# A change to a kernel

A Trainium2 kernel in raw Bass for eight cores. Each change is traced through the code before it is run; then its result is given, and at the end why.

## The inputs

From the reference program:

~~~python
kernel_name = 'mk_macaron_d1_jaxref_4096_92d49c'
def setup_inputs(seed: int = 0):
    np.random.seed(seed)
    _w = jnp.asarray
    def _L0_attn_setup():
        import jax, jax.numpy as jnp
        import numpy as np
        BH = 32
        BW = 32
        key = jax.random.key(seed)
        k1, k2, k3, k4 = jax.random.split(key, 4)
        B, S, K, N = (2, 2048, 4096, 4096)
        data = jax.random.normal(k1, (B, S, K), dtype=jnp.float32)
        weight = jax.random.normal(k2, (N, K), dtype=jnp.float32) * 0.02
        bias = jax.random.normal(k3, (N,), dtype=jnp.float32) * 0.02
        Nb, Kb = (N // BH, K // BW)
        block_on = jax.random.uniform(k4, (Nb, Kb)) < 0.3
        mask = jnp.repeat(jnp.repeat(block_on, BH, axis=0), BW, axis=1).astype(jnp.int32)
        return {'data': data, 'mask': mask, 'weight': weight, 'bias': bias}
    _L0_attn_in = _L0_attn_setup()
    def _L0_ffn_setup():
        import jax, jax.numpy as jnp
        import numpy as np
        HIDDEN = 4096
        INTER = 11008
        B, S = (4, 2048)
        def _qlinear(x, w_int8, scale):
            w = w_int8.astype(jnp.float32) * scale[:, None]
            return jnp.einsum('bsh,oh->bso', x, w)
        key = jax.random.key(seed)
        kx, kg, ku, kd, ksg, ksu, ksd = jax.random.split(key, 7)
        x = jax.random.normal(kx, (B, S, HIDDEN), dtype=jnp.float32)
        w_gate = jax.random.randint(kg, (INTER, HIDDEN), -128, 128, dtype=jnp.int32).astype(jnp.int8)
        w_up = jax.random.randint(ku, (INTER, HIDDEN), -128, 128, dtype=jnp.int32).astype(jnp.int8)
        w_down = jax.random.randint(kd, (HIDDEN, INTER), -128, 128, dtype=jnp.int32).astype(jnp.int8)
        s_gate = jax.random.uniform(ksg, (INTER,), dtype=jnp.float32, minval=0.5, maxval=1.5) * 0.01
        s_up = jax.random.uniform(ksu, (INTER,), dtype=jnp.float32, minval=0.5, maxval=1.5) * 0.01
        s_down = jax.random.uniform(ksd, (HIDDEN,), dtype=jnp.float32, minval=0.5, maxval=1.5) * 0.01
        return {'x': x, 'w_gate': w_gate, 's_gate': s_gate, 'w_up': w_up, 's_up': s_up, 'w_down': w_down, 's_down': s_down}
    _L0_ffn_in = _L0_ffn_setup()
    _d = {
        "L0_attn_data": _L0_attn_in["data"],
        "L0_attn_mask": _L0_attn_in["mask"],
        "L0_attn_weight": _L0_attn_in["weight"],
        "L0_attn_bias": _L0_attn_in["bias"],
        "L0_ffn_w_gate": _L0_ffn_in["w_gate"],
        "L0_ffn_s_gate": _L0_ffn_in["s_gate"],
        "L0_ffn_w_up": _L0_ffn_in["w_up"],
        "L0_ffn_s_up": _L0_ffn_in["s_up"],
        "L0_ffn_w_down": _L0_ffn_in["w_down"],
        "L0_ffn_s_down": _L0_ffn_in["s_down"],
    }
    _x0 = _d["L0_attn_data"]
    _d["L0_attn_data"] = jax.random.normal(jax.random.fold_in(jax.random.key(seed), 1), (2, 4096, 4096), dtype=_x0.dtype)
    del _x0
    return _d
~~~

## The kernel

This version passes the check below. Parts that the changes do not touch are left out, as marked.

~~~python
import contextlib
import numpy as np
import concourse.bass as bass
import concourse.mybir as mybir
from concourse.bass_utils import run_bass_kernel_spmd
F32 = mybir.dt.float32
F16 = mybir.dt.float16
BF16 = mybir.dt.bfloat16
I8 = mybir.dt.int8
I32 = mybir.dt.int32
U8 = mybir.dt.uint8
ALU = mybir.AluOpType
AF = mybir.ActivationFunctionType
AX = mybir.AxisListType
NCORE = 8
D = 4096
TOK = 1024
TH = 512
NP = 43
NQ = 16
# ... lines 21 to 27 stand in the diff
NL = 6
JP1, JP6, JP5, JP2, JP7, JP3, JP4 = range(7)
BANK_OF = {JP4: 0, JP1: 0, JP2: 0, JP6: 1, JP7: 1, JP5: 2, JP3: 2}
OPENS = (JP4, JP1, JP6, JP5)
ORD_STD = (JP4, JP1, JP6, JP5, JP7, JP2, JP3)
ORD_LATE = (JP1, JP2, JP6, JP5, JP7, JP3, JP4)
XREG = 16384
PLACE = (0, 2, 3, 4, 5, 6, 1)
WOFF = 7 * XREG
WPAR = 7 * 4096
TOFF = WOFF + 2 * WPAR
# ... lines 39 to 43 left out
        self.k, self.kind, self.idx, self.grp = k, kind, idx, grp
# ... lines 45 to 49 left out
        self.f, self.kind, self.idx, self.chunk, self.n = f, kind, idx, chunk, n
        self.mode = mode
        self.order = ORD_LATE if mode == "late" else ORD_STD
        self.units = []
        self.first = self.last = False
        self.stats = kind == "d" and f == 0 and chunk == len(CHUNKS) - 1
        self.gp = f * NP + idx if kind == "gu" else None
        self.gs = f * (NP - 1) + idx - 1 if kind == "gu" else None
# ... lines 58 to 60 left out
    groups = []
# ... lines 62 to 66 left out
        for c, (p0, p1) in enumerate(CHUNKS):
# ... lines 68 to 81 left out
def build_nc():
    nc = bass.Bass("TRN2", target_bir_lowering=False)
    x_in = nc.dram_tensor("x", [TOK, D], F32, kind="ExternalInput").ap()
    xt_in = nc.dram_tensor("xt", [32, 2, 128, TH], F32, kind="ExternalInput").ap()
    wg = nc.dram_tensor("wg", [NP, 4, 128, 2048], I8, kind="ExternalInput").ap()
    wu = nc.dram_tensor("wu", [NP, 4, 128, 2048], I8, kind="ExternalInput").ap()
    wd = [nc.dram_tensor(f"wd{c}", [NQ, 4, 128, (p1 - p0) * 128], I8,
                         kind="ExternalInput").ap()
          for c, (p0, p1) in enumerate(CHUNKS)]
    wa = nc.dram_tensor("wa", [32, 128, 4096], F32, kind="ExternalInput").ap()
    mask = nc.dram_tensor("mask", [D, D], I32, kind="ExternalInput").ap()
    sgv_d = nc.dram_tensor("sgv", [128, 86], F32, kind="ExternalInput").ap()
    suv_d = nc.dram_tensor("suv", [128, 86], F32, kind="ExternalInput").ap()
    sdv_d = nc.dram_tensor("sdv", [128, 32], F32, kind="ExternalInput").ap()
    bia_d = nc.dram_tensor("bia", [128, 32], F32, kind="ExternalInput").ap()
    idf_d = nc.dram_tensor("idf", [128, 128], F32, kind="ExternalInput").ap()
    idh_d = nc.dram_tensor("idh", [128, 128], F16, kind="ExternalInput").ap()
    onef_d = nc.dram_tensor("onef", [128, 128], F32, kind="ExternalInput").ap()
    ind4_d = nc.dram_tensor("ind4", [128, 4], F32, kind="ExternalInput").ap()
    rbuf = nc.dram_tensor("rbuf", [32, 2, 128, TH], F32).ap()
# ... lines 102 to 107 stand in the diff
    arena_h = arena.__enter__()
    base = nc.lookup_mloc(arena_h).addr
    def sb(name, shape, dtype, off):
        return nc.alloc_sbuf_tensor_at(name, shape, dtype, offset=base + off)
    def wslot(par, s):
        return WOFF + par * WPAR + s * 4096
# ... lines 114 to 118 left out
    S1C, S4C, S5C, U2, U3 = [
        [sb(f"{n}{r}", [128, TH], F32, TOFF + r * 10240 + i * 2048) for r in range(2)]
        for i, n in enumerate(("S1C", "S4C", "S5C", "U2_", "U3_"))]
    HT = sb("HT", [128, 8 * TH], F16, TOFF + 20480)
# ... lines 123 to 136 stand in the diff
          3: [sb(f"RLB{i}", [128, 2 * TH], F32, wslot(p, s))
              for i, (p, s) in enumerate(((0, 1), (0, 2), (1, 1), (1, 2)))]}
# ... lines 139 to 142 left out
    AWOFF = [PLACE[2] * XREG + 8192, PLACE[4] * XREG, PLACE[4] * XREG + 8192,
             PLACE[1] * XREG, PLACE[1] * XREG + 8192, PLACE[2] * XREG,
# ... lines 145 to 154 stand in the diff
        co[0] += nbytes
        return t
    SGV = const("SGV", [128, 86], F32, 352)
    SUV = const("SUV", [128, 86], F32, 352)
    SDV = const("SDV", [128, 32], F32, 128)
    BIA = const("BIA", [128, 32], F32, 128)
    IDF = const("IDF", [128, 128], F32, 512)
    IDH = const("IDH", [128, 128], F16, 256)
    ONEF = const("ONEF", [128, 128], F32, 512)
    IND4 = const("IND4", [128, 4], F32, 32)
# ... lines 165 to 168 left out
    SD1 = const("SD1", [128, 8], F32, 32)
    RS1 = const("RS1", [128, 8], F32, 32)
    NB1 = const("NB1", [128, 8], F32, 32)
    SMX = const("SMX", [128, 2], F32, 32)
    SRW = const("SRW", [1, 2], F32, 32)
    SBC = const("SBC", [128, 2], F32, 32)
    SAL = const("SAL", [128, 2], F32, 32)
    assert co[0] <= 209216
    def region(r):
        return XALL[:, PLACE[r] * 8192:(PLACE[r] + 1) * 8192]
# ... lines 179 to 183 left out
    groups = make_groups()
    NG = len(groups)
    PERF = NG // 2
    units = [u for g in groups for u in g.units]
    KF = len(units) // 2
# ... lines 189 to 205 left out
    NSEQ = 8 * 48
# ... lines 207 to 212 left out
    EV = ([(nt, h) for h in range(2) for nt in range(NF)]
          + [(nt, h) for nt in range(NF, NAT - NL) for h in range(2)]
          + [(nt, h) for h in range(2) for nt in range(NAT - NL, NAT)])
    EVI = {e: i for i, e in enumerate(EV)}
    EL0, EL1 = 64 - 2 * NL, 64 - NL
    def abank(nt, h):
# ... lines 219 to 232 stand in the diff
    PERG = 7
# ... lines 234 to 236 left out
        lo = PERG * (g.idx - 2)
        return list(range(lo, min(lo + PERG, 256)))
    st = contextlib.ExitStack()
    with st:
        PS = [st.enter_context(nc.psum_tensor(f"PS{i}", [128, 512], F32))
              for i in range(8)]
        def sem(name):
            return st.enter_context(nc.semaphore(name))
        c_init = sem("c_init")
# ... lines 246 to 249 left out
        h_ld = [sem(f"h_ld{r}") for r in range(7)]
        m_ld = sem("m_ld")
        b_ld = sem("b_ld")
# ... lines 253 to 268 stand in the diff
        pe_tr = sem("pe_tr")
        pe_msk = sem("pe_msk")
        pe_stat = sem("pe_stat")
        pe_at = [sem(f"pe_at{h}") for h in range(2)]
# ... lines 273 to 280 left out
        ac_sq = sem("ac_sq")
        ac_msq = sem("ac_msq")
        ac_mean = sem("ac_mean")
        ac_std = sem("ac_std")
# ... lines 285 to 290 stand in the diff
        dv_t2 = sem("dv_t2")
        dv_t3 = sem("dv_t3")
        dv_t4 = sem("dv_t4")
        dv_s = [sem(f"dv_s{i}") for i in range(4)]
# ... lines 295 to 303 left out
        dv_as = sem("dv_as")
# ... lines 305 to 314 left out
        dv_at = sem("dv_at")
        block = st.enter_context(nc.Block())
        XORDER = [(i // 4, i % 4) for i in range(8)]
        def pre_pieces(grp):
            if grp.f or grp.kind == "gu" or grp.chunk != 1 or grp.idx == 0:
# ... lines 320 to 325 stand in the diff
        def w_cnt(u):
            return 16 * (u.k // 2 + 1)
        def pool_prog(g):
# ... lines 329 to 334 left out
            def w_load(u, quad):
                n = u.n * 128
                if u.kind == "d":
                    src = wd[u.grp.chunk][u.idx]
                else:
                    src = (wg if u.kind == "g" else wu)[u.idx]
                old = u.k - 2
                if old >= 0:
                    g.wait_ge(pe_j[(JP1, JP2, JP7, JP4)[quad]], old + 1)
                    if quad == 0:
                        g.wait_ge(dv_s[2], old + 1)
                    if quad == 1:
                        g.wait_ge(dv_s[3], old + 1)
                    if quad == 3:
                        g.wait_ge(dv_s[0], old + 1)
                if u.k == KF and quad in (0, 3):
                    g.wait_ge(dv_ap, 32)
                if u.k == KF and quad in (1, 2):
                    g.wait_ge(pe_at[1], 25)
                if u.k == KF + 1 and quad == 0:
# ... lines 355 to 360 stand in the diff
                if nt < NAW:
# ... lines 362 to 375 stand in the diff
                        a_load(nt)
                else:
                    g.wait_ge(x_ld[2], 16)
                plain_load(f, 1)
# ... lines 380 to 396 stand in the diff
                if i >= 3:
# ... lines 398 to 418 left out
            def r_load(s):
                if s % 192 >= NRT:
                    sy.wait_ge(r_st[s % NRT], 16 * (s // NRT))
                    if 128 <= s - NRT < 192:
                        sy.wait_ge(ac_sq, s - NRT - 127)
                        sy.wait_ge(dv_as, s - NRT - 127)
                dk, h = r_tile(s)
                src = xt_in if s < 64 else rbuf
                sy.dma_start(RT[s % NRT][:], src[dk][h]).then_inc(r_ld[s % NRT], 16)
# ... lines 428 to 432 left out
            def ln_load(ln, i):
                s = LNB[ln] * 32 + i
                h, dk = i // 16, 2 * (i % 16)
                if i >= 4:
                    sy.wait_ge(dv_ap, s - 3)
                elif ln == 2:
                    sy.wait_ge(pe_j[(JP4, JP1, JP6, JP5)[i]], KF - 1)
                    sy.wait_ge(dv_s[(0, 2, 3, 1)[i]], KF - 1)
                elif i == 2:
                    sy.wait_ge(dv_wtm, NAT - NPRE)
                elif i == 3:
                    sy.wait_ge(pe_at[1], 26)
                for d in (dk, dk + 1):
                    if ln == 2:
# ... lines 447 to 471 stand in the diff
                    nxt = gs[gi + 1] if gi + 1 < len(gs) else None
                    if grp.kind == "gu":
# ... lines 474 to 476 left out
                        continue
# ... lines 478 to 484 stand in the diff
                            sy.wait_ge(dv_bmt, 1)
                            sy.dma_start(bmd, BMT[:]).then_inc(b_st, 16)
# ... lines 487 to 513 stand in the diff
                src = bass.AP(bmd.tensor, bmd.offset + sub * 128,
                              [[0, 32], [512, 32], [1, 128]])
# ... lines 516 to 538 stand in the diff
                ln_load(2, 3)
# ... lines 540 to 572 stand in the diff
            while i < 32:
                ln_load(3, i)
                i += 1
            ffn(1)
            for i in range(NRT):
# ... lines 578 to 591 stand in the diff
                    if gq == 2:
# ... lines 593 to 618 left out
            def bank_free(u, j):
# ... lines 620 to 637 left out
                elif v.kind == "u":
                    t.wait_ge(dv_h, 4 * v.grp.gp + HCNT["std"][0])
                else:
                    t.wait_ge(dv_r, 8 * v.grp.dn + 5 + v.role)
            def product(u, j):
# ... lines 643 to 649 stand in the diff
                        bank_free(u, 0)
                    else:
                        t.wait_ge(dv_t4, g.f + 1)
                        if u.kind == "g":
                            t.wait_ge(ac_sg[0], g.gs + 1)
# ... lines 655 to 708 left out
            def attend(nt, h, lo, hi):
                for kk in range(lo, hi):
                    ins = t.matmul(PS[abank(nt, h)][:],
                                   AW[nt % NAW][:, kk * 128:(kk + 1) * 128],
                                   xtile(kk, h), start=kk == 0, stop=kk == 31,
# ... lines 714 to 721 stand in the diff
# ... lines 722 to 747 left out
            for h in range(2):
                for nt in range(NAT - NL, NAT):
                    t.wait_ge(dv_wtm, nt - NPRE + 1)
                    t.wait_ge(dv_at, aprev[nt, h] + 1)
                    attend(nt, h, 0, 16)
                    if h == 1 and nt == NAT - NL:
                        stat(3, 0)
# ... lines 755 to 762 stand in the diff
                    if h == 0 and i == 12:
                        stat(3, 1)
# ... lines 765 to 781 stand in the diff
                             AF.Sqrt).then_inc(ac_sd, 1)
# ... lines 783 to 801 left out
# ... lines 802 to 809 stand in the diff
            def square(s_, src, dst):
                if s_ % 64 >= 2:
                    s.wait_ge(dv_aq, s_ - 1)
                s.activation(dst, src, AF.Square).then_inc(ac_sq, 1)
# ... lines 814 to 826 left out
            def late(grp):
# ... lines 828 to 843 left out
# ... lines 844 to 852 stand in the diff
                    else:
                        s.wait_ge(dv_r, 8 * prev.dn + 3)
# ... lines 855 to 869 stand in the diff
                for u in grp.units:
                    if prev.kind == "gu":
                        s.wait_ge(dv_h, 4 * prev.gp + HCNT[prev.mode][5])
                    else:
                        s.wait_ge(dv_r, 8 * prev.dn + 4)
# ... lines 875 to 905 stand in the diff
# ... lines 906 to 909 left out
            def ffn(f):
                gs = groups[f * PERF:(f + 1) * PERF]
                for x in range(4):
# ... lines 913 to 919 stand in the diff
# ... lines 920 to 931 left out
# ... lines 932 to 969 stand in the diff
# ... lines 970 to 983 left out
# ... lines 984 to 991 stand in the diff
                    v.wait_ge(pe_tr, 4 * (i - 1))
# ... lines 993 to 998 stand in the diff
                n = u.n * 128
                w = WSL[u.par]
                if u.k >= 2:
                    v.wait_ge(pe_j[JP5], u.k - 1)
                    v.wait_ge(pe_j[JP6], u.k - 1)
# ... lines 1004 to 1129 left out
            def add_sum(ln, n, h, first, src, ready, cnt):
                acc = {2: AC2, 3: AC3}[ln][0][h]
                v.wait_ge(ready, cnt)
                if first:
                    v.tensor_scalar_mul(acc[:], src[:], 1.0).then_inc(dv_as, 1)
                else:
                    v.wait_ge(dv_as, n)
                    v.tensor_tensor(acc[:], src[:], acc[:], ALU.add).then_inc(dv_as, 1)
            def add_sq(ln, n, h, first, src):
# ... lines 1139 to 1142 left out
                else:
                    v.wait_ge(dv_aq, n)
                    v.tensor_tensor(acc[:], src[:], acc[:], ALU.add).then_inc(dv_aq, 1)
            def down_sq(grp, t):
                n = 8 * grp.dn + t - 128
                add_sq(2, n, RTILES[t][2], n < 2, PS[6 + t % 2])
# ... lines 1149 to 1155 stand in the diff
                            mask_piece(todo.pop(0))
                sums_b(ua)
                sums_b(ub)
                mask_due(1)
# ... lines 1160 to 1172 stand in the diff
                    c22(ua)
# ... lines 1174 to 1190 left out
                for u in grp.units:
# ... lines 1192 to 1197 left out
                    c22(u)
# ... lines 1199 to 1206 stand in the diff
                r_add(ub, 5)
# ... lines 1208 to 1215 left out
                if grp.stats and grp.last:
# ... lines 1217 to 1235 stand in the diff
                u2(ua)
# ... lines 1237 to 1282 left out
            def wtm(nt):
                v.wait_ge(a_ld[nt % NAW], 16 * (nt // NAW + (nt % NAW >= NPRE)))
                if nt == NPRE:
                    v.wait_ge(b_ld, 16)
                w, b = AW[nt % NAW][:], BMEP[:]
                blocks = bass.AP(w.tensor, w.offset, [w.ap[0], [128, 32], [32, 4], [1, 32]])
                v.tensor_tensor(
                    blocks, blocks,
                    bass.AP(b.tensor, b.offset + nt * 4,
                            [b.ap[0], [128, 32], [1, 4], [0, 32]]),
# ... lines 1293 to 1306 stand in the diff
            def x_all(r):
                return region(r)[:, 0:8192]
# ... lines 1309 to 1355 left out
            for i in range(32):
# ... lines 1357 to 1361 left out
                if i == 7:
# ... lines 1363 to 1378 stand in the diff
                    wtm(nt + 3)
# ... lines 1380 to 1425 left out
    wa = np.ascontiguousarray(np.asarray(L0_attn_weight, dtype=np.float32)
                              .reshape(32, 128, 32, 128).transpose(0, 3, 2, 1)
                              ).reshape(32, 128, D)
# ... lines 1429 to 1459 left out
~~~

## The check

Each version is built for the chip and then run in the instruction-level simulator with its race detector on. The run must end, and the outputs must be finite and agree with the reference within bounds. A version can fail by a data race, a semaphore race, a deadlock, NaN or inf, wrong values, a read of memory that it has not written, or a refusal by the build. The simulator fills memory that was never written with NaN and refuses most reads of bytes that still belong to an earlier tile. The race detector takes semaphore waits and drains, with what follows from them, as order. Queue order serves between TensorE's matmuls and transposes, except in the row-tile case below; on another engine it does not order a compute instruction's write after an earlier compute instruction's read, whatever the distance. It also counts as data races, when nothing orders them, two engines on one PSUM bank and 32-partition quadrant, reads included; two matmuls from different row tiles of one tiling mode into one bank and quadrant; and two Pool instructions in which different Q7 cores both read or both write the same 16 partitions, the cores being counted from each operand's start partition. A wait on an engine's compute instruction covers its earlier compute instructions. Most reads of SBUF or PSUM bytes last written under another tensor's name are refused, padding included.

## Change 1, to the kernel above

~~~diff
--- before.py
+++ after.py
@@ -21,7 +21,8 @@
 CHUNKS = [(0, 15), (15, 29), (29, 43)]
 EPS = 1e-5
 NAT = 32
-NRT = 5
+NRT = 6
+NATT = 10
 NPRE = 7
 NAW = 9
 NF = 6
@@ -102,6 +103,7 @@
     hsp = nc.dram_tensor("hsp", [7, 128, NP * TH], F16).ap()
     bmd = nc.dram_tensor("bmd", [128, 128], BF16).ap()
     bmx = nc.dram_tensor("bmx", [128, D], BF16).ap()
+    bmc = nc.dram_tensor("bmc", [128, 1024], BF16).ap()
     awm = nc.dram_tensor("awm", [NPRE, 128, D], BF16).ap()
     out_d = nc.dram_tensor("out", [32, 2, 128, TH], F32, kind="ExternalOutput").ap()
     arena = nc.sbuf_tensor("ARENA", [128, 209216], U8)
@@ -123,14 +125,16 @@
     SG0 = sb("SG0", [128, TH], F32, TOFF + 28672)
     MSK = sb("MSK", [128, 512], I32, TOFF + 30720)
     RT = [sb(f"RT{i}", [128, TH], F32, TOFF + 20480 + 2048 * i) for i in range(NRT)]
-    TAIL = [PLACE[r] * XREG + 14 * 1024 for r in (0, 3, 5)]
-    AC2 = [[sb(f"AC2_{i}{h}", [128, TH], F32, (TAIL + [TOFF + 30720])[2 * i + h])
+    AC2 = [[sb(f"AC2_{i}{h}", [128, TH], F32,
+               PLACE[(0, 3, 5, 6)[2 * i + h]] * XREG + 14 * 1024)
             for h in range(2)] for i in range(2)]
     AC3 = [[sb(f"AC3_{i}{h}", [128, TH], F32, TOFF + 24576 + (2 * i + h) * 2048)
             for h in range(2)] for i in range(2)]
     MEAN = [sb(f"MEAN{h}", [128, TH], F32, TOFF + 4096 * h) for h in range(2)]
     RSTD = [sb(f"RSTD{h}", [128, TH], F32, TOFF + 4096 * h + 2048) for h in range(2)]
-    AT = [sb(f"AT{i}", [128, TH], F32, TOFF + 8192 + 2048 * i) for i in range(8)]
+    AT = [sb(f"AT{i}", [128, TH], F32,
+             TOFF + 8192 + 2048 * i if i < 8 else wslot(1, 6) + 2048 * (i - 8))
+          for i in range(NATT)]
     SQA = [sb(f"SQA{i}", [128, TH], F32, wslot(0, 5) + 2048 * i) for i in range(2)]
     RL = {2: [sb(f"RLA{i}", [128, 2 * TH], F32, wslot(0, s))
               for i, s in enumerate((6, 0, 1, 2))],
@@ -145,10 +149,9 @@
              wslot(0, 3), wslot(1, 2), wslot(1, 4)]
     AW = [sb(f"AW{i}", [128, D], BF16, AWOFF[i]) for i in range(NAW)]
     BMEP = sb("BMEP", [128, D], BF16, wslot(1, 0))
-    BMQ = [sb(f"BMQ{i}", [128, 1024], BF16, PLACE[r] * XREG + 14336)
-           for i, r in enumerate((0, 3, 5, 6))]
+    BMC = sb("BMC", [128, 1024], BF16, PLACE[0] * XREG + 14336)
     AP = [sb(f"AP{i}", [128, 1024], BF16, PLACE[r] * XREG + 14336)
-          for i, r in enumerate((1, 2, 4))]
+          for i, r in enumerate((1, 2, 4, 6))]
     co = [COFF]
     def const(name, shape, dtype, nbytes):
         t = sb(name, shape, dtype, co[0])
@@ -219,14 +222,14 @@
         if nt < NF:
             return (nt + 6 * h) % 8
         if nt >= NAT - NL:
-            return 4 * h + (nt - NAT + NL) % 4
-        return 2 * (nt % 2) + h
+            return 4 * (1 - h) + (nt - NAT + NL) % 4
+        return (4 + 2 * (nt - NF)) % 8 + h
     aprev = {}
     held = {}
     for i, e in enumerate(EV):
         aprev[e] = held.get(abank(*e))
         held[abank(*e)] = i
-    STATB = {2: ((0, 3), (6, 7)), 3: ((0, 1), (2, 3))}
+    STATB = {2: ((0, 3), (6, 7)), 3: ((4, 5), (2, 3))}
     LNB = {2: 0, 3: 1}
     ADONE = {2: (62, 64), 3: (64 + EL1, 128)}
     PLB = ((4, 5, 6, 7), (0, 1, 2, 3))
@@ -253,16 +256,16 @@
         a_ld = [sem(f"a_ld{i}") for i in range(NAW)]
         aw_ld = [sem(f"aw_ld{i}") for i in range(NPRE)]
         bq_ld = sem("bq_ld")
-        ap_ld = [sem(f"ap_ld{i}") for i in range(3)]
+        ap_ld = [sem(f"ap_ld{i}") for i in range(4)]
         r_ld = [sem(f"r_ld{i}") for i in range(NRT)]
         l_ld = [sem(f"l_ld{i}") for i in range(4)]
-        at_ld = [sem(f"at_ld{i}") for i in range(8)]
+        at_ld = [sem(f"at_ld{i}") for i in range(NATT)]
         r_st = [sem(f"r_st{i}") for i in range(NRT)]
-        at_st = [sem(f"at_st{i}") for i in range(8)]
+        at_st = [sem(f"at_st{i}") for i in range(NATT)]
         h_st = sem("h_st")
         b_st = sem("b_st")
         bx_st = sem("bx_st")
-        ap_st = [sem(f"ap_st{i}") for i in range(3)]
+        ap_st = [sem(f"ap_st{i}") for i in range(4)]
         pe_j = [sem(f"pe_j{j}") for j in range(7)]
         pe_pl = sem("pe_pl")
         pe_scl = sem("pe_scl")
@@ -285,6 +288,7 @@
         dv_scl = sem("dv_scl")
         dv_st6 = sem("dv_st6")
         dv_eps = sem("dv_eps")
+        dv_rs1 = sem("dv_rs1")
         dv_nb = sem("dv_nb")
         dv_t2a = sem("dv_t2a")
         dv_t1 = sem("dv_t1")
@@ -320,6 +324,8 @@
                 return []
             lo = 4 * (grp.idx - 1)
             return list(range(lo, lo + 4))
+        def at_cnt(e):
+            return 16 * (e // NATT + 1)
         K0 = groups[NP + NQ // 2 - 1].units[1].k
         def w_slot(u, quad):
             return WSL[u.par][(JP1, JP2, JP7, JP4)[quad]]
@@ -355,6 +361,11 @@
                     g.wait_ge(dv_wtm, NAT - NPRE)
                 if u.k == KF + 1 and quad in (1, 2):
                     g.wait_ge(pe_at[1], 27)
+                if u.k == KF + 1 and quad == 3:
+                    for i in range(8, NATT):
+                        g.wait_ge(at_st[i], 16 * len(range(i, 64, NATT)))
+                    g.wait_ge(dv_as, 64 + 50 + NATT)
+                    g.wait_ge(ac_sq, 64 + 50 + NATT)
                 g.dma_start(w_slot(u, quad)[:, 0:n], src[quad]).then_inc(
                     w_ld[u.par][quad], 16)
             def a_load(nt):
@@ -362,14 +373,33 @@
                     g.wait_ge(pe_j[(JP2, JP3)[nt - NPRE]], KF)
                 else:
                     g.wait_ge(pe_at[1], nt - NAW + 1)
+                    g.wait_ge(pe_at[0], nt - 3)
                 g.dma_start(AW[nt % NAW][:], wa[nt]).then_inc(a_ld[nt % NAW], 16)
             def piece_load(p):
-                if p < 3:
-                    g.wait_ge(pe_j[(JP6, JP5, JP7)[p]], K0 + 1)
+                if p < 4:
+                    g.wait_ge(pe_j[(JP6, JP5, JP7, JP4)[p]], K0 + 1)
                 else:
-                    g.wait_ge(ap_st[p % 3], 16 * (p // 3))
-                g.dma_start(AP[p % 3][:], wa[p // 4][:, (p % 4) * 1024:(p % 4 + 1) * 1024]
-                            ).then_inc(ap_ld[p % 3], 16)
+                    g.wait_ge(ap_st[p % 4], 16 * (p // 4))
+                g.dma_start(AP[p % 4][:], wa[p // 4][:, (p % 4) * 1024:(p % 4 + 1) * 1024]
+                            ).then_inc(ap_ld[p % 4], 16)
+            def h_load(grp, i):
+                p0, p1 = CHUNKS[grp.chunk]
+                n = p1 - p0
+                j, q = ORD_STD[i // 4], i % 4
+                lo, hi = n * q // 4, n * (q + 1) // 4
+                if q == 0:
+                    g.wait_ge(pe_j[j], grp.units[0].k)
+                if i == 0:
+                    g.wait_ge(h_st, 16 * (grp.f * NP + p1))
+                g.dma_start(region(j)[:, lo * TH:hi * TH],
+                            hsp[j][:, (p0 + lo) * TH:(p0 + hi) * TH]).then_inc(h_ld[j], 16)
+            due = [max(2 * (i // 4) + 1, 1 + i * 4 // 5) for i in range(28)]
+            def paced(grp, x, u):
+                for i in range(28):
+                    if due[i] == x:
+                        if i % 4:
+                            g.wait_ge(pe_j[ORD_STD[x % 14 // 2]], u.k + 1)
+                        h_load(grp, i)
             for f in range(2):
                 if f == 1:
                     for nt in range(NPRE, NAT):
@@ -380,17 +410,31 @@
                 plain_load(f, 0)
                 if f == 0:
                     g.wait_ge(x_ld[1], 48)
-                for grp in groups[f * PERF:(f + 1) * PERF]:
-                    todo = pre_pieces(grp)
-                    for quad in ((0, 1, 2, 3) if grp.mode == "late" else (3, 0, 2, 1)):
-                        for u in grp.units:
-                            w_load(u, quad)
-                        if todo:
-                            piece_load(todo.pop(0))
+                gs = groups[f * PERF:(f + 1) * PERF]
+                for gi, grp in enumerate(gs):
+                    if not grp.units:
+                        continue
+                    if grp.mode == "late":
+                        for quad in range(4):
+                            for u in grp.units:
+                                w_load(u, quad)
+                        continue
+                    for x in range(14):
+                        j, r = ORD_STD[x // 2], x % 2
+                        if j in (JP4, JP1, JP7, JP2):
+                            w_load(grp.units[r], {JP4: 3, JP1: 0, JP7: 2, JP2: 1}[j])
+                        if grp.first:
+                            paced(grp, x, gs[gi - 1].units[r])
+                        elif gs[gi - 1].first:
+                            paced(gs[gi - 1], 14 + x, gs[gi - 1].units[r])
+                    for p in pre_pieces(grp):
+                        piece_load(p)
         block.gpsimd(pool_prog)
         def sync_prog(sy):
             sy.dma_start(XIN[0][:, 0:2048], x_in[0:128, 0:2048]).then_inc(x_half, 16)
             sy.dma_start(XIN[0][:, 2048:4096], x_in[0:128, 2048:4096]).then_inc(x_ld[0], 16)
+            for dst, src in ((IDH, idh_d), (IDF, idf_d), (ONEF, onef_d)):
+                sy.dma_start(dst[:], src).then_inc(c_init, 16)
             for i, (h, tb) in enumerate(XORDER):
                 if i == 0:
                     continue
@@ -447,25 +491,25 @@
                         q = r_seq[d, h]
                         sy.wait_ge(r_st[q % NRT], 16 * (q // NRT + 1))
                     else:
-                        sy.wait_ge(at_st[2 * (d % 4) + h], 16 * (d // 4 + 1))
+                        e = EVI[d, h]
+                        sy.wait_ge(at_st[e % NATT], at_cnt(e))
                 r = rbuf[dk][h]
                 b = RL[ln][i % 4][:]
                 sy.dma_start(
                     bass.AP(b.tensor, b.offset, [b.ap[0], [TH, 2], [1, TH]]),
                     bass.AP(r.tensor, r.offset, [[TH, 128], [2 * 128 * TH, 2], [1, TH]])
                 ).then_inc(l_ld[i % 4], 16)
-            def at_load(nt, h):
-                if nt >= 4:
-                    e = EVI[nt - 4, h]
-                    sy.wait_ge(at_st[2 * (nt % 4) + h], 16 * (nt // 4))
-                    sy.wait_ge(dv_as, 64 + e + 1)
-                    sy.wait_ge(ac_sq, 64 + e + 1)
-                sy.dma_start(AT[2 * (nt % 4) + h][:], rbuf[nt][h]).then_inc(
-                    at_ld[2 * (nt % 4) + h], 16)
-            def at_store(nt, h):
-                sy.wait_ge(dv_at, EVI[nt, h] + 1)
-                sy.dma_start(rbuf[nt][h], AT[2 * (nt % 4) + h][:]).then_inc(
-                    at_st[2 * (nt % 4) + h], 16)
+            def at_load(e):
+                nt, h = EV[e]
+                if e >= NATT:
+                    sy.wait_ge(at_st[e % NATT], 16 * (e // NATT))
+                    sy.wait_ge(dv_as, 64 + e - NATT + 1)
+                    sy.wait_ge(ac_sq, 64 + e - NATT + 1)
+                sy.dma_start(AT[e % NATT][:], rbuf[nt][h]).then_inc(at_ld[e % NATT], 16)
+            def at_store(e):
+                nt, h = EV[e]
+                sy.wait_ge(dv_at, e + 1)
+                sy.dma_start(rbuf[nt][h], AT[e % NATT][:]).then_inc(at_st[e % NATT], 16)
             def ffn(f):
                 gs = groups[f * PERF:(f + 1) * PERF]
                 for gi, grp in enumerate(gs):
@@ -478,7 +522,7 @@
                     s0 = 8 * grp.dn
                     if grp.first and grp.chunk == 0:
                         sy.wait_ge(h_st, 16 * NP * (f + 1))
-                        for s in range(s0, s0 + 3):
+                        for s in range(s0, s0 + 5):
                             r_load(s)
                     if f == 0 and grp.chunk == 0:
                         if grp.idx == 1:
@@ -487,27 +531,21 @@
                         if 2 <= grp.idx < 6:
                             block_rows(grp.idx - 2)
                     if f == 0 and grp.chunk == 1 and grp.idx == 0:
-                        mask_quarters()
-                    todo = pre_pieces(grp)
+                        mask_first()
+                    for p in pre_pieces(grp):
+                        piece_store(p)
                     end = s0 + 8 if nxt is None else NSEQ
                     if nxt is None and f == 0:
                         before_attention()
                     for t in range(8):
                         s = s0 + t
-                        if todo and t in (0, 4):
-                            piece_store(todo.pop(0))
-                            if t == 0:
-                                piece_store(todo.pop(0))
-                        if nxt is None and f == 0 and t == 4:
-                            sy.wait_ge(pe_j[JP2], KF - 1)
-                            sy.wait_ge(dv_s[3], KF)
-                            aw_load(6)
-                            sy.dma_start(BMEP[:], bmx).then_inc(b_ld, 16)
+                        if nxt is None and f == 0 and t == 3:
+                            sy.wait_ge(pe_j[JP7], KF)
+                            aw_load(1)
+                            aw_load(2)
                         r_store(s)
-                        if s + 3 < end:
-                            r_load(s + 3)
-                    if todo:
-                        piece_store(todo.pop(0))
+                        if s + 5 < end:
+                            r_load(s + 5)
             def block_rows(sub):
                 if sub == 0:
                     sy.wait_ge(b_st, 16)
@@ -516,23 +554,26 @@
                 d = bmx[sub * 32:(sub + 1) * 32]
                 sy.dma_start(bass.AP(d.tensor, d.offset, [[D, 32], [128, 32], [1, 128]]),
                              src).then_inc(bx_st, 16)
-            def mask_quarters():
-                sy.wait_ge(bx_st, 64)
-                for q, j in enumerate((JP1, JP2, JP3, JP4)):
-                    sy.wait_ge(pe_j[j], K0 + 1)
-                    sy.dma_start(BMQ[q][:], bmx[:, q * 1024:(q + 1) * 1024]).then_inc(
-                        bq_ld, 16)
+                src = bass.AP(bmd.tensor, bmd.offset + sub * 128,
+                              [[0, 32], [512, 32], [1, 32]])
+                d = bmc[sub * 32:(sub + 1) * 32]
+                sy.dma_start(bass.AP(d.tensor, d.offset, [[1024, 32], [32, 32], [1, 32]]),
+                             src).then_inc(bx_st, 16)
+            def mask_first():
+                sy.wait_ge(bx_st, 128)
+                sy.wait_ge(pe_j[JP1], K0 + 1)
+                sy.dma_start(BMC[:], bmc).then_inc(bq_ld, 16)
             def piece_store(p):
                 sy.wait_ge(dv_am, p + 1)
                 sy.dma_start(awm[p // 4][:, (p % 4) * 1024:(p % 4 + 1) * 1024],
-                             AP[p % 3][:]).then_inc(ap_st[p % 3], 16)
+                             AP[p % 4][:]).then_inc(ap_st[p % 4], 16)
             def aw_load(nt):
                 sy.dma_start(AW[nt][:], awm[nt]).then_inc(aw_ld[nt], 16)
             def before_attention():
                 for i in range(3):
                     ln_load(2, i)
-                for i in range(3):
-                    sy.wait_ge(ap_st[i], 16 * len(range(i, 4 * NPRE, 3)))
+                for i in range(4):
+                    sy.wait_ge(ap_st[i], 16 * NPRE)
                 sy.wait_ge(pe_j[JP6], KF)
                 aw_load(3)
                 aw_load(4)
@@ -540,33 +581,35 @@
                 sy.wait_ge(pe_j[JP5], KF)
                 aw_load(5)
                 aw_load(0)
-                sy.wait_ge(pe_j[JP7], KF)
-                aw_load(1)
-                aw_load(2)
             ffn(0)
-            for i in range(4, 12):
+            for i in range(4, 8):
+                ln_load(2, i)
+            sy.wait_ge(pe_j[JP2], KF - 1)
+            sy.wait_ge(dv_s[3], KF)
+            aw_load(6)
+            for i in range(8, 12):
                 ln_load(2, i)
             for i in range(NRT):
                 sy.wait_ge(r_st[i], 16 * len(range(i, 192, NRT)))
             sy.wait_ge(dv_as, 64)
             sy.wait_ge(ac_sq, 64)
-            for nt in range(4):
-                for h in range(2):
-                    at_load(nt, h)
-            for i in range(12, 32):
+            for e in range(NATT):
+                at_load(e)
+            for i in range(12, 18):
                 ln_load(2, i)
-            for e, (nt, h) in enumerate(EV[:EL1]):
+            sy.dma_start(BMEP[:], bmx).then_inc(b_ld, 16)
+            for i in range(18, 32):
+                ln_load(2, i)
+            for e in range(EL1):
                 if e == EL0:
                     for i in range(4):
                         ln_load(3, i)
-                at_store(nt, h)
-                if e >= 2 and EV[e - 2][0] + 4 < NAT:
-                    at_load(EV[e - 2][0] + 4, EV[e - 2][1])
+                at_store(e)
+                if e >= 2 and e + NATT - 2 < 64:
+                    at_load(e + NATT - 2)
             i = 4
             for e in range(EL1, 64):
-                at_store(*EV[e])
-                if e >= EL1 + 1 and EV[e - 1][0] + 4 < NAT:
-                    at_load(EV[e - 1][0] + 4, EV[e - 1][1])
+                at_store(e)
                 for _ in range(2):
                     ln_load(3, i)
                     i += 1
@@ -578,14 +621,16 @@
                 sy.wait_ge(r_st[i], 16 * len(range(i, NSEQ, NRT)))
         block.sync(sync_prog)
         def pe_prog(t):
-            t.wait_ge(c_init, 16 * 8)
-            t.wait_ge(dv_scl, 2)
-            t.matmul(PS[7][0:1, 0:128], SMX[:, 0:1], IDF[:], start=True, stop=True)
-            t.matmul(PS[7][0:1, 128:256], SMX[:, 1:2], IDF[:], start=True,
-                     stop=True).then_inc(pe_scl, 1)
-            t.wait_ge(dv_scl, 4)
-            t.matmul(PS[6][:, 0:2], ONEF[0:1, :], SRW[:], start=True, stop=True).then_inc(
-                pe_scl, 1)
+            def scales(i):
+                if i == 0:
+                    t.wait_ge(dv_scl, 2)
+                    t.matmul(PS[7][0:1, 0:128], SMX[:, 0:1], IDF[:], start=True, stop=True)
+                    t.matmul(PS[7][0:1, 128:256], SMX[:, 1:2], IDF[:], start=True,
+                             stop=True).then_inc(pe_scl, 1)
+                else:
+                    t.wait_ge(dv_scl, 4)
+                    t.matmul(PS[6][:, 0:2], ONEF[0:1, :], SRW[:], start=True,
+                             stop=True).then_inc(pe_scl, 1)
             def transposes(i):
                 t.wait_ge(ac_nrm, i + 1)
                 for gq in range(4):
@@ -643,7 +688,7 @@
                 g = u.grp
                 late = g.mode == "late"
                 if g.first:
-                    t.wait_ge(h_ld[j], 16 * (len(CHUNKS) * g.f + g.chunk + 1))
+                    t.wait_ge(h_ld[j], 64 * (len(CHUNKS) * g.f + g.chunk + 1))
                 if j == JP4:
                     t.wait_ge(w_ld[u.par][3], w_cnt(u))
                     if not late:
@@ -714,8 +759,12 @@
                                    skip_group_check=True)
                     if kk == 31:
                         ins.then_inc(pe_at[h], 1)
+            t.wait_ge(c_init, 16 * 8)
             for i in range(4):
                 transposes(i)
+                if i < 2:
+                    scales(i)
+            t.wait_ge(dv_scl, 7)
             t.wait_ge(ac_xt, 16)
             for r in range(2):
                 t.wait_ge(wp_ld[r], 64)
@@ -755,8 +804,8 @@
                     attend(nt, h, 16, 32)
             for r in range(2):
                 t.wait_ge(wp_ld[r], 128)
-            t.wait_ge(dv_at, 64)
             for h in range(2):
+                t.wait_ge(dv_at, (EL1, 64)[h])
                 for i in range(16):
                     t.wait_ge(dv_ap, 32 + 16 * h + i + 1)
                     plain(h, 2 * i, 2 * i + 2)
@@ -765,17 +814,9 @@
             strassen(1)
         block.tensor(pe_prog)
         def act_prog(s):
-            for dst, src in ((IDH, idh_d), (SGV, sgv_d), (SUV, suv_d), (IDF, idf_d),
-                             (ONEF, onef_d), (SDV, sdv_d), (BIA, bia_d), (IND4, ind4_d)):
+            for dst, src in ((SGV, sgv_d), (SUV, suv_d), (SDV, sdv_d), (BIA, bia_d),
+                             (IND4, ind4_d)):
                 s.dma_start(dst[:], src).then_inc(c_init, 16)
-            def h_load(grp, j):
-                c = 0 if grp.kind == "gu" else grp.chunk + 1
-                p0, p1 = CHUNKS[c]
-                s.wait_ge(pe_j[j], grp.units[1].k + 1)
-                if j == ORD_STD[0]:
-                    s.wait_ge(h_st, 16 * (grp.f * NP + p1))
-                s.dma_start(region(j)[:, 0:(p1 - p0) * TH],
-                            hsp[j][:, p0 * TH:p1 * TH]).then_inc(h_ld[j], 16)
             def norm(i):
                 s.wait_ge(dv_eps, i + 1)
                 s.activation(SD1[:, i:i + 1], MV[:, 2 * i + 1:2 * i + 2],
@@ -802,8 +843,8 @@
             def plain_silu(f, x):
                 s.wait_ge(pe_pl, 8 * f + 4 * (x // 2) + x % 2 + 1)
                 if f == 1 and x == 0:
-                    for i in range(8):
-                        s.wait_ge(at_st[i], 16 * 8)
+                    for i in range(NATT):
+                        s.wait_ge(at_st[i], 16 * len(range(i, 64, NATT)))
                 col = (x % 2) * NP
                 s.activation(SGP[x][:], PS[PLB[x // 2][x % 2]][:], AF.Silu,
                              scale=SGV[:, col:col + 1]).then_inc(ac_pl, 1)
@@ -844,9 +885,8 @@
                 silu(ua, 1, U2[0], U2[0])
                 s.wait_ge(dv_c21, ua.k + 1)
                 silu(ua, 2, S4C[0], S4C[0])
-            def std(grp, prev, nxt):
+            def std(grp, prev):
                 ua, ub = grp.units
-                change = nxt is not None and nxt.first
                 for u in grp.units:
                     if prev.kind == "gu":
                         s.wait_ge(dv_h, 4 * prev.gp + HCNT[prev.mode][3])
@@ -855,15 +895,11 @@
                     s.wait_ge(pe_j[JP4], u.k + 1)
                     s.activation(S4C[u.role][:], PS[grp.banks[u.role][0]][:],
                                  AF.Copy).then_inc(ac_s4, 1)
-                if change:
-                    h_load(grp, JP4)
                 for u in grp.units:
                     s.wait_ge(dv_u3, u.k - 1)
                     s.wait_ge(pe_j[JP1], u.k + 1)
                     s.activation(S1C[u.role][:], PS[grp.banks[u.role][0]][:],
                                  AF.Copy).then_inc(ac_s1, 1)
-                if change:
-                    h_load(grp, JP1)
                 if prev.stats:
                     for i in (6, 7):
                         down_square(prev, i)
@@ -875,31 +911,21 @@
                     s.wait_ge(pe_j[JP5], u.k + 1)
                     s.activation(S5C[u.role][:], PS[grp.banks[u.role][2]][:],
                                  AF.Copy).then_inc(ac_s5, 1)
-                if change:
-                    h_load(grp, JP6)
-                    h_load(grp, JP5)
                 if grp.kind == "gu":
                     s.wait_ge(dv_c21, ua.k + 1)
                     silu(ua, 2, S4C[0], S4C[0])
                     s.wait_ge(dv_c22, ua.k + 1)
                     silu(ua, 3, S5C[0], S5C[0])
-                if change:
-                    h_load(grp, JP7)
-                if grp.kind == "gu":
                     s.wait_ge(dv_h, 4 * prev.gp + HCNT[prev.mode][0])
                     s.wait_ge(pe_j[JP2], ua.k + 1)
                     silu(ua, 0, SG0, PS[grp.banks[0][0]])
-                if change:
-                    h_load(grp, JP2)
-                if grp.kind == "gu":
                     s.wait_ge(dv_c12, ua.k + 1)
                     silu(ua, 1, U2[0], U2[0])
-                if change:
-                    h_load(grp, JP3)
                 if grp.stats:
                     for i in range(6):
                         down_square(grp, i)
                     if grp.last:
+                        s.activation(SD1[:, 0:1], SD1[:, 0:1], AF.Sqrt)
                         down_square(grp, 6)
                         ln_std(2, 0)
                         down_square(grp, 7)
@@ -913,7 +939,7 @@
                     plain_silu(f, x)
                 late(gs[1])
                 for i in range(2, len(gs)):
-                    std(gs[i], gs[i - 1], gs[i + 1] if i + 1 < len(gs) else None)
+                    std(gs[i], gs[i - 1])
             norm(0)
             norm(1)
             to_regions(0)
@@ -932,38 +958,42 @@
             to_regions(7)
             ffn(0)
             ln_std(2, 1)
-            for e, (nt, h) in enumerate(EV):
+            for e in range(64):
                 if e == EL1:
                     ln_std(3, 0)
                 s.wait_ge(dv_at, e + 1)
-                square(64 + e, AT[2 * (nt % 4) + h][:], SQA[e % 2][:])
+                square(64 + e, AT[e % NATT][:], SQA[e % 2][:])
             ln_std(3, 1)
             ffn(1)
         block.scalar(act_prog)
         def dve_prog(v):
-            v.wait_ge(c_init, 16 * 8)
-            v.tensor_reduce(SMX[:, 0:1], SGV[:], AX.X, ALU.max,
-                            apply_absolute_value=True).then_inc(dv_scl, 1)
-            v.tensor_reduce(SMX[:, 1:2], SUV[:], AX.X, ALU.max,
-                            apply_absolute_value=True).then_inc(dv_scl, 1)
-            v.wait_ge(pe_scl, 1)
-            v.tensor_reduce(SRW[0:1, 0:1], PS[7][0:1, 0:128], AX.X,
-                            ALU.max).then_inc(dv_scl, 1)
-            v.tensor_reduce(SRW[0:1, 1:2], PS[7][0:1, 128:256], AX.X,
-                            ALU.max).then_inc(dv_scl, 1)
-            v.wait_ge(pe_scl, 2)
-            v.tensor_scalar(SBC[:], PS[6][:, 0:2], 1.0001 * D, 1e-10, ALU.mult,
-                            ALU.max).then_inc(dv_scl, 1)
-            v.wait_ge(dv_scl, 5)
-            v.tensor_tensor(SAL[:, 0:1], SBC[:, 0:1], SBC[:, 1:2],
-                            ALU.mult).then_inc(dv_scl, 1)
-            v.wait_ge(dv_scl, 6)
-            v.reciprocal(SAL[:, 1:2], SAL[:, 0:1]).then_inc(dv_scl, 1)
-            v.wait_ge(dv_scl, 7)
-            v.tensor_scalar(SUV[:], SUV[:], SAL[:, 1:2], 2.0 ** -25, ALU.mult,
-                            ALU.mult).then_inc(dv_scl, 1)
-            v.tensor_scalar(SDV[:], SDV[:], SAL[:, 0:1], 2.0 ** 24, ALU.mult,
-                            ALU.mult).then_inc(dv_scl, 1)
+            def scales(i):
+                if i == 0:
+                    v.wait_ge(c_init, 16 * 8)
+                    v.tensor_reduce(SMX[:, 0:1], SGV[:], AX.X, ALU.max,
+                                    apply_absolute_value=True).then_inc(dv_scl, 1)
+                    v.tensor_reduce(SMX[:, 1:2], SUV[:], AX.X, ALU.max,
+                                    apply_absolute_value=True).then_inc(dv_scl, 1)
+                elif i == 1:
+                    v.wait_ge(pe_scl, 1)
+                    v.tensor_reduce(SRW[0:1, 0:1], PS[7][0:1, 0:128], AX.X,
+                                    ALU.max).then_inc(dv_scl, 1)
+                    v.tensor_reduce(SRW[0:1, 1:2], PS[7][0:1, 128:256], AX.X,
+                                    ALU.max).then_inc(dv_scl, 1)
+                elif i == 2:
+                    v.wait_ge(pe_scl, 2)
+                    v.tensor_scalar(SBC[:], PS[6][:, 0:2], 1.0001 * D, 1e-10, ALU.mult,
+                                    ALU.max).then_inc(dv_scl, 1)
+                    v.wait_ge(dv_scl, 5)
+                    v.tensor_tensor(SAL[:, 0:1], SBC[:, 0:1], SBC[:, 1:2],
+                                    ALU.mult).then_inc(dv_scl, 1)
+                    v.wait_ge(dv_scl, 6)
+                    v.reciprocal(SAL[:, 1:2], SAL[:, 0:1]).then_inc(dv_scl, 1)
+                    v.wait_ge(dv_scl, 7)
+                    v.tensor_scalar(SUV[:], SUV[:], SAL[:, 1:2], 2.0 ** -25, ALU.mult,
+                                    ALU.mult).then_inc(dv_scl, 1)
+                    v.tensor_scalar(SDV[:], SDV[:], SAL[:, 0:1], 2.0 ** 24, ALU.mult,
+                                    ALU.mult).then_inc(dv_scl, 1)
             for i in range(8):
                 m = slice(2 * i, 2 * i + 1)
                 e = slice(2 * i + 1, 2 * i + 2)
@@ -984,8 +1014,8 @@
                 v.wait_ge(dv_st6, 2 * i + 2)
                 v.tensor_scalar_add(MV[:, e], MV[:, e], EPS).then_inc(dv_eps, 1)
                 v.wait_ge(ac_sd, i + 1)
-                v.reciprocal(RS1[:, c], SD1[:, c]).then_inc(dv_scl, 1)
-                v.wait_ge(dv_scl, 9 + i + 1)
+                v.reciprocal(RS1[:, c], SD1[:, c]).then_inc(dv_rs1, 1)
+                v.wait_ge(dv_rs1, i + 1)
                 v.tensor_scalar(NB1[:, c], MV[:, m], RS1[:, c], -1.0, ALU.mult,
                                 ALU.mult).then_inc(dv_nb, 1)
                 if i >= 2:
@@ -993,6 +1023,7 @@
                 v.tensor_scalar(XNH[i % 2][:, 2048:4096], XIN[i % 3][:, 2048:4096],
                                 MV[:, m], RS1[:, c], ALU.subtract, ALU.mult).then_inc(
                                     dv_nrm, 1)
+                scales(i)
             main(v)
         def main(v):
             def sums_a(u):
@@ -1149,7 +1180,6 @@
             def std(grp, prev, nxt):
                 ua, ub = grp.units
                 todo = pieces(grp)
-                ahead = pre_pieces(grp)
                 def mask_due(n):
                     for _ in range(n):
                         if todo:
@@ -1160,13 +1190,11 @@
                 if prev.stats:
                     down_sq(prev, 6)
                     down_sq(prev, 7)
-                if ahead:
-                    mask_ahead(ahead.pop(0))
                 u2(ua)
                 u2(ub)
                 mask_due(1)
-                if ahead:
-                    mask_ahead(ahead.pop(0))
+                for p in pre_pieces(grp):
+                    mask_ahead(p)
                 if grp.kind == "gu":
                     u3(ua)
                     c21(ua)
@@ -1199,8 +1227,6 @@
                     r_add(u, t + 1)
                     if grp.stats:
                         down_sq(grp, t)
-                if ahead:
-                    mask_ahead(ahead.pop(0))
                 r_add(ua, 4)
                 if grp.stats:
                     down_sq(grp, 3)
@@ -1217,19 +1243,17 @@
                     return
                 c12(ub)
                 r_add(ub, 7)
-                if ahead:
-                    mask_ahead(ahead.pop(0))
             def mask_ahead(p):
                 nt, q = p // 4, p % 4
-                v.wait_ge(ap_ld[p % 3], 16 * (p // 3 + 1))
-                if p < 4:
-                    v.wait_ge(bq_ld, 64)
-                w, b = AP[p % 3][:], BMQ[q][:]
+                v.wait_ge(ap_ld[p % 4], 16 * (p // 4 + 1))
+                if p == 0:
+                    v.wait_ge(bq_ld, 16)
+                w, b = AP[p % 4][:], BMC[:]
                 blocks = bass.AP(w.tensor, w.offset, [w.ap[0], [128, 8], [32, 4], [1, 32]])
                 v.tensor_tensor(
                     blocks, blocks,
-                    bass.AP(b.tensor, b.offset + nt * 4,
-                            [b.ap[0], [128, 8], [1, 4], [0, 32]]),
+                    bass.AP(b.tensor, b.offset + q * 256 + nt * 4,
+                            [b.ap[0], [32, 8], [1, 4], [0, 32]]),
                     ALU.mult).then_inc(dv_am, 1)
             def late(grp, nxt):
                 ua, ub = grp.units
@@ -1293,14 +1317,14 @@
                     ALU.mult).then_inc(dv_wtm, 1)
             def attended(e):
                 nt, h = EV[e]
-                at = AT[2 * (nt % 4) + h]
+                at = AT[e % NATT]
                 v.wait_ge(pe_at[h], nt + 1)
-                v.wait_ge(at_ld[2 * (nt % 4) + h], 16 * (nt // 4 + 1))
+                v.wait_ge(at_ld[e % NATT], at_cnt(e))
                 v.scalar_tensor_tensor(at[:], PS[abank(nt, h)][:], BIA[:, nt:nt + 1],
                                        at[:], ALU.add, ALU.add).then_inc(dv_at, 1)
             def att_sum(e):
                 nt, h = EV[e]
-                add_sum(3, 64 + e, h, nt == 0, AT[2 * (nt % 4) + h], dv_at, e + 1)
+                add_sum(3, 64 + e, h, nt == 0, AT[e % NATT], dv_at, e + 1)
             def att_sq(e):
                 nt, h = EV[e]
                 add_sq(3, 64 + e, h, nt == 0, SQA[e % 2])
@@ -1363,16 +1387,16 @@
                     ln_var(2, 1)
                     ln_rstd(2, 1)
                 if i == 17:
-                    for e in range(4):
+                    for e in range(NF):
                         attended(e)
-            for e in range(4):
+            wtm(7)
+            for e in range(NF):
                 att_sum(e)
                 att_sq(e)
-            wtm(7)
-            for e in range(4, 64 - NL):
+            for e in range(NF, EL1):
                 attended(e)
                 att_sum(e)
-                if e == 8:
+                if e == NF + 4:
                     wtm(8)
                 nt, h = EV[e]
                 if e >= 2 * NF and (h == 1 or nt >= NAT - NL) and nt + 3 < NAT:
~~~

### Trace

1. Diff in order.
 - NRT goes 5→6 and NATT=10 is added. DRAM `bmc` is added.
 - AC2 moves to the tails (byte 14336) of regions 0, 3, 5, 6.
 - AT gains slots 8 and 9 in wslot(1,6).
 - BMQ×4 becomes one BMC (region 0 tail). AP goes 3→4, with AP3 at region 6's tail.
 - `abank` and STATB[3] banks change.
 - Semaphore lists `ap_ld`, `ap_st`, `at_ld`, `at_st` are resized, and `dv_rs1` is added.
 - Pool: extra waits in `w_load` and `a_load`, four-way pieces, and `h_load` moved here from ACT in quarters.
 - SP: three constants, AT events by e, r_load lookahead 3→5, `bmc` rows, `mask_first`, reordered `aw_load` and BMEP.
 - PE: `scales` between transposes, `h_ld` counts of 64, plain waits on `dv_at` per half.
 - ACT: h_load removed, and a dummy Sqrt on SD1.
 - DVE: `scales` spread over the norm loop, pieces together, `attended` for 6 events.

2. RT ring. RT5 is at TOFF+30720..32767, over MSK. Mask pieces end at gu idx 38 (7 per group, 256), and the bmd store follows them. The first loads s=0..4 wait `h_st` 16*43, so HT (RT0-3) and SG0 (RT4) are consumed. At trip s, `r_store(s)` comes first, then `r_load(s+5)` into slot (s-1)%6, waiting on store s-1 and, in the statistics range, on `ac_sq` and `dv_as` s-128. At t=7 of a stats group that is tile 6, squared by ACT in the next group ahead of anything needing tile 4. Could that block? The next group's tiles 0 to 3 are already issued, and its squares 6 and 7 need only its early products. s=192 gives slot 0, 32 earlier uses and a wait for 16*32. Consistent.

3. AT ring. Slots 8 and 9 fill wslot(1,6), 4096 bytes. Neighbours: BMEP (1,0)-(1,1), AW7 (1,2)-(1,3), AW8 (1,4)-(1,5), SQA (0,5). None overlaps. The first fill follows `dv_as` 64 and `ac_sq` 64. `at_load(e+8)` takes the slot of e-2 and waits for its store, its sum and its square. The slot's last events are e=58 and 59. The weight load at KF+1 quad 3 waits 64+50+10=124, which covers 59, and the full `at_st` counts of slots 8 and 9. Closed.

4. Attention banks. In the last six, h=0 uses banks 4..7 and h=1 uses 0..3. stat(3,0) on banks 4,5 comes after ADONE 64+58, so those banks are evacuated. stat(3,1) on 2,3 comes after 128. Plain h=0 uses 4..7 after `dv_at` 58, all h=0 reads; h=1 uses 0..3 after 64. `aprev` is recomputed. The six `attended` at i==17 need h=0 of nt 0..5, whose AT loads SP issued before ln_load 12. No cycle.

5. Pool h_load. i=0 is due at x=1 and i=27 at x=22 (trip 8 of the next group). At x=17, i=20 waits JP1 (ORD_STD[1]) of the chunk's first group, whose region arrived at x≤7. Region JP2 (i 20..23) is in by x=19, before Pool's JP2 weight load at trip x=24 waits on that product. Four DMAs of 16 give 64 per region, matching the PE wait. Widths of 15 split at 3, 7, 11, 15. Closed.

6. BMEP now loads after `ln_load(2,17)`, past `dv_as` 64. DVE first needs it at wtm(7), after the 32 applies, and SP issues the load without needing wtm(7). `a_load(nt)` waits `pe_at[0]` nt-3: nt=9 needs 6, nt=31 needs 28, neither needing its own weights. Constants: 3 from SP plus 5 from ACT make 128 counts.

7. `scales` on PE writes PS[7] after transposes(0) and PS[6] after transposes(1). The banks the transposes use are in left-out lines, so nothing is concluded. The waits `dv_scl` 2, 4, 7 are met by DVE after i=0, 1, 2 without a cycle. The dummy Sqrt touches SD1 column 0, whose earlier uses lie many waits back.

8. Tails. Chunks 1 and 2 use 14*512*2 = 14336 bytes of a region, so tails are free from `K0+1`. `piece_load` p=0..3 waits JP6, JP5, JP7, JP4, matching regions 1, 2, 4, 6. BMC waits JP1 and region 0. bx_st reaches 8*16=128. The `bmc` index q*256+nt*4 with step 32 over 8 blocks stays below 1024.

9. Those tails are reused: AC2 indices 0..3 lie at regions 0, 3, 5, 6. AC2[0][0] overlays BMC, a DVE read followed by a DVE write. SP waits `dv_am` 28 before piece_store(27) and later issues r_loads on which DVE waits, so this is ordered.

10. AC2[1][1] overlays AP3 exactly, in region 6. AP3's last reader is not DVE but a DMA: `piece_store(27)`, issued by SP in chunk 1 idx 7, `AP[p % 4][:]).then_inc(ap_st[p % 4], 16)`, bringing `ap_st[3]` to 112. Who waits for 112 before the first AC2[1][1] write? Pool's last wait is for p=27, 16*6=96, which covers only p=23. SP waits 16*NPRE=112 in `before_attention`, in the last group of chunk 2. The AC2[1][1] write is the first h=1 `add_sq` of the first stats group, chunk 2 idx 0, seven groups earlier. The printed part of `add_sq`, and `down_sq`, name only `dv_aq`. Lines 1139-1142 are left out and unchanged, and before the change AC2 shared no bytes with any AP.

11. Could another DMA's completion stand in? r_loads issued after store 27 are waited for by DVE, and r_st by SP. But the Trainium skill's DMA page says completion is not FIFO per issuing engine, and that a later DMA's count says nothing about an earlier one's remaining engines. So store 27 may still read AP3 while DVE overwrites it. Before the change, AC2's region tails were 0, 3, 5 and AP's were 1, 2, 4, so no store read them.

12. AP0..AP2 (regions 1, 2, 4) share no tail with AC2, so only AP3 is exposed. Forecast: the one fault found is an unordered SBUF pair, the DMA read of AP3 for piece 27 against the DVE write of AC2[1][1]. It exists on every schedule, though long distance in time hides it from the values. A race report is expected; the remaining doubt is whether the detector credits queue order between DMAs.

Verdict before the run: it fails with a data race (chance of passing: 25 in 100).

### Result

The version passed the check. It also gave the right result on a Trainium2 chip.

## Why change 1 passed

A near version failed with a data race:

~~~text
RaceCondition: Single-core race (core 0)
WRITE(W1S6_57) without proper synchronization with prior op READ(AT8_105) that updates at_st8 to 96, but this WRITE only waited on at_st8 >= 80. Both are SDMA packets (numbered per (queue, engine) ring, over the whole run, in the order their producers registered them): prior is packets on HWDGE queue of SP (qSPDynamicHW) engines 0,1,2,3,4,5,6,7,8,9,10,11,12,13,14,15 (#899 on engine 0); current is packets on SWDGE queue 0 (qPoolDynamic) engines 0,1,2,3,4,5,6,7,8,9,10,11,12,13,14,15 (#688 on engine 0): different DMA queues, and nothing but a waited semaphore orders packets across queues. Remedy: [cut]
[cut]
~~~

From that version to this one:

~~~diff
--- before.py
+++ after.py
@@ -362,4 +362,9 @@
                 if u.k == KF + 1 and quad in (1, 2):
                     g.wait_ge(pe_at[1], 27)
+                if u.k == KF + 1 and quad == 3:
+                    for i in range(8, NATT):
+                        g.wait_ge(at_st[i], 16 * len(range(i, 64, NATT)))
+                    g.wait_ge(dv_as, 64 + 50 + NATT)
+                    g.wait_ge(ac_sq, 64 + 50 + NATT)
                 g.dma_start(w_slot(u, quad)[:, 0:n], src[quad]).then_inc(
                     w_ld[u.par][quad], 16)
~~~

The fragile place is the weight slot of parity 1, region JP4. `wslot(1, 6)` now holds AT8 and AT9, and Pool refills it at `u.k == KF + 1` with `quad == 3`. The near version's message names exactly this pair: `WRITE(W1S6_57)` against `READ(AT8_105)`, with `at_st8` at 96 but only 80 waited for.

Slot 8 serves events 8, 18, 28, 38, 48 and 58, so its last store brings `at_st8` to 6 × 16 = 96. The 80 matches the wait in `at_load(58)`, 16 × (58 // 10). The added line `g.wait_ge(at_st[i], 16 * len(range(i, 64, NATT)))` asks for 96 on both slots. The waits for 124 on `dv_as` and `ac_sq` cover the sums and squares up to event 59. The store is on SP's queue and the load on Pool's; the message says only a waited semaphore orders packets across queues.

AP3 and AC2[1][1] do share bytes. Their likely order is that `piece_store(27)` is followed on SP's queue by residual loads. Both span 128 partitions, hence all 16 engines. The Trainium skill's DMA page says that within one engine's queue a later completion guarantees an earlier descriptor has finished reading. DVE's wait on those loads stands in left-out lines.

The trace in hindsight. Step 11 went wrong. It took "completion is not FIFO per issuing engine" as deciding, but that passage concerns DMAs using different numbers of engines, and writes. The pair in step 10 is a store's read of AP3, and the same page says an earlier descriptor on one engine's queue has finished reading when a later one completes.

The printed shapes show it: `AP[p % 4][:]` and `RT[s % NRT][:]` both have 128 partitions. In the group that stores piece 27, `for p in pre_pieces(grp):` runs before the loop holding `r_load(s + 5)`, so tiles 125 onward are loaded after the store, and the first statistics tile is 128.

Step 5 also misread one wait. For i=20, `if i % 4:` is false, so that load waits on `pe_j[JP2]` through `if q == 0:`; the JP1 wait applies to i=21. Step 12 repeated step 11's error: its forecast of an unordered pair on every schedule rested on that step alone, and the detector reported none. Step 3 did reach the near version's fault and its closing waits.

To carry over. When a buffer read by a DMA store is reused, check whether a later DMA on the same queue and the same engines has been waited for, since that covers the store's read. When the new writer is a DMA on another queue, check that its issuing engine has such a wait, or a wait on the store's full final count.
